# A change to a kernel

A Trainium2 kernel in Tile for eight cores. Each change is traced through the code before it is run; then its result is given, and at the end why.

## The inputs

From the reference program:

~~~python
kernel_name = 'mk_metaformer_d1_conv_nchw384_r4_7182b7'
~~~

The reference program's inputs, by name, type and shape, before any split over the cores:

~~~text
x: bfloat16 [32, 96, 56, 56]
L0_conv_Wf: bfloat16 [384, 96]
L0_conv_bf: bfloat16 [384]
L0_conv_Wv: bfloat16 [384, 96]
L0_conv_bv: bfloat16 [384]
L0_conv_Wp: bfloat16 [96, 384]
L0_conv_bp: bfloat16 [96]
L0_conv_sim_alpha: bfloat16 [1]
L0_conv_sim_beta: bfloat16 [1]
L0_ffn_W1: bfloat16 [384, 96]
L0_ffn_b1: bfloat16 [384]
L0_ffn_W2: bfloat16 [96, 384]
L0_ffn_b2: bfloat16 [96]
~~~

## The kernel

This version passes the check below.

~~~python
import ml_dtypes
import numpy as np
import concourse.bass as bass
import concourse.tile as tile
from concourse import mybir
from concourse.libnrt import PhysicalAddress, get_dma_mask_from_physical, logical_to_physical_core_id
BF = mybir.dt.bfloat16
F32 = mybir.dt.float32
F16 = mybir.dt.float16
I32 = mybir.dt.int32
I16 = mybir.dt.int16
AF = mybir.ActivationFunctionType
OP = mybir.AluOpType
X = mybir.AxisListType.X
NR = 8
NT = 1568
NQ = 784
TW = 112
GROUPS = list(range(8))
MAGIC = 0x5F3759DF
NTN = 8
B_AT = {6: [(0, 0.3)], 7: [(1, 0.3)], 8: [(2, 0.0), (3, 0.5)], 9: [(4, 0.0), (5, 0.5)], 10: [(6, 0.2), (7, 0.5)]}
C_AT = {8: [(0, 0.1)], 9: [(1, 0.1), (2, 0.4)], 10: [(3, 0.0), (4, 0.1), (5, 0.2)], 11: [(6, 0.0), (7, 0.5)]}
def input_shard_spec():
    return {"x": (None, None, "hbm", None)}
def _bf_table():
    cols = {}
    parts = []
    at = 0
    def put(name, arr):
        nonlocal at
        full = np.zeros((128, arr.shape[1]), np.float32)
        full[: arr.shape[0]] = arr
        cols[name] = (at, at + arr.shape[1])
        at += arr.shape[1]
        parts.append(full)
    put("ident", np.eye(128))
    pool = np.zeros((TW, 7, 16))
    for i in range(7):
        for k in range(TW):
            row, col = 4 * i + k // 28, k % 28
            pool[k, i, (row // 7) * 4 + col // 7] = 1.0
    put("pool", pool.reshape(TW, -1))
    head = np.zeros((128, 3, 8))
    for j in range(3):
        for p in range(128):
            head[p, j, (128 * j + p) // 48] = 1.0
    put("head", head.reshape(128, -1))
    sel = np.zeros((96, 255))
    sel[:, 127] = 1.0
    put("sel", sel)
    put("ones", np.ones((128, 128)))
    return np.concatenate(parts, 1).astype(ml_dtypes.bfloat16), cols
def _f32_table():
    ind1 = np.zeros((128, 76), np.float32)
    ind1[:76] = 1.0 / (76 * 96)
    ind2 = np.zeros((128, 96), np.float32)
    for o in range(95):
        for k in range(95):
            if o // 19 == k // 19:
                ind2[k, o] = 1.0 / (19 * 384)
    return np.concatenate([np.eye(128, dtype=np.float32), ind1, ind2, np.ones((128, 128), np.float32)], 1)
def _sel_table():
    t = np.zeros((8, NR, 2), np.float32)
    for p in range(8):
        for r in range(NR):
            img = 4 * r + p // 2
            g = img // 6
            lo = (4 * r) // 6
            if g < 5:
                t[p, r, g - lo] = 1.0
    return t.reshape(8, NR * 2)
def kernel(tc, ins, outs):
    nc = tc.nc
    out_d = outs[0]
    bft, bcol = _bf_table()
    cb_d = nc.inline_tensor(bft)
    cf_d = nc.inline_tensor(_f32_table())
    cs_d = nc.inline_tensor(_sel_table())
    one_d = nc.inline_tensor(np.ones((1, NT), ml_dtypes.bfloat16))
    scr = nc.dram_tensor("ln_scr", [2 * NR, 28, 56], BF, kind="Internal")
    recv = nc.dram_tensor("recv_buf", [NR, 8, 96, NT], BF, kind="Internal")
    pid_sp = nc.sync.partition_id()
    from contextlib import ExitStack
    with ExitStack() as es:
        es.enter_context(nc.allow_low_precision(reason="bf16 data"))
        es.enter_context(nc.allow_non_contiguous_dma(reason="small weights"))
        const = es.enter_context(tc.sbuf_pool(name="const", bufs=1))
        work = es.enter_context(tc.sbuf_pool(name="work", bufs=2))
        small = es.enter_context(tc.sbuf_pool(name="small", bufs=3))
        keep = es.enter_context(tc.sbuf_pool(name="keep", bufs=1))
        big = es.enter_context(tc.psum_pool(name="big", bufs=2))
        lps = es.enter_context(tc.psum_pool(name="lps", bufs=1))
        smp = es.enter_context(tc.psum_pool(name="smp", bufs=2))
        def bigt():
            return big.tile([128, 1024], F32, name="ps_big")
        def lt():
            return lps.tile([128, 1024], F32, name="ps_l")
        def trt():
            return smp.tile([128, 512], F32, name="ps_sm")[:].bitcast(BF)
        def smt():
            return smp.tile([128, 512], F32, name="ps_sm")
        cb = const.tile([128, bft.shape[1]], BF, name="cb")
        nc.sync.dma_start(out=cb[:], in_=cb_d[:, :])
        c = lambda n: cb[:, bcol[n][0]:bcol[n][1]]
        ident = c("ident")
        poolind = c("pool").rearrange("p (i m) -> p i m", m=16)
        headind = c("head").rearrange("p (j h) -> p j h", h=8)
        sel = c("sel")
        ones = c("ones")
        def load_x(r, after=None):
            xt = keep.tile([96, NT], BF, name=f"xt{r}")
            q = pid_sp // 2
            src = ins["x"][bass.ds(q + 4 * r, 1), :, :, :].rearrange("o c h w -> (o c) (h w)")
            if after is not None:
                nc.vector.tensor_copy(xt[0:1, 0:1], after[0:1, 0:1])
            nc.sync.dma_start(out=xt[:], in_=src)
            return xt
        xts = [None] * NR
        xts[0] = load_x(0)
        wf = const.tile([48, 8, 97], BF, name="wf")
        wv = const.tile([48, 8, 97], BF, name="wv")
        nc.sync.dma_start(out=wf[:, :, 0:96], in_=ins["L0_conv_Wf"][:, :].rearrange("(h p) c -> p h c", p=48))
        nc.scalar.dma_start(out=wf[:, :, 96], in_=ins["L0_conv_bf"][:].rearrange("(h p) -> p h", p=48))
        cf = const.tile([128, 128 + 76 + 96 + 128], F32, name="cf")
        nc.sync.dma_start(out=cf[:], in_=cf_d[:, :])
        identf, ind1, ind2, onesf = cf[:, 0:128], cf[:, 128:204], cf[:, 204:300], cf[:, 300:428]
        nc.sync.dma_start(out=wv[:, :, 0:96], in_=ins["L0_conv_Wv"][:, :].rearrange("(h p) c -> p h c", p=48))
        nc.scalar.dma_start(out=wv[:, :, 96], in_=ins["L0_conv_bv"][:].rearrange("(h p) -> p h", p=48))
        wp = const.tile([96, 384], BF, name="wp")
        nc.sync.dma_start(out=wp[:], in_=ins["L0_conv_Wp"][:, :])
        w1 = const.tile([76, 5, 96], BF, name="w1")
        nc.sync.dma_start(out=w1[:], in_=ins["L0_ffn_W1"][0:380, :].rearrange("(g p) c -> p g c", p=76))
        w2 = const.tile([96, 384], BF, name="w2")
        nc.sync.dma_start(out=w2[:], in_=ins["L0_ffn_W2"][:, :])
        W1T = const.tile([97, 384], BF, name="W1T")
        nc.scalar.dma_start(out=W1T[96:97, :], in_=ins["L0_ffn_b1"][:].unsqueeze(0))
        vec = const.tile([128, 4], BF, name="vec")
        nc.scalar.dma_start(out=vec[0:96, 0:1], in_=ins["L0_conv_bp"][:].unsqueeze(1))
        nc.scalar.dma_start(out=vec[0:96, 1:2], in_=ins["L0_ffn_b2"][:].unsqueeze(1))
        nc.scalar.dma_start(out=vec[:, 2:3], in_=ins["L0_conv_sim_alpha"][:].unsqueeze(0).to_broadcast([128, 1]))
        nc.scalar.dma_start(out=vec[:, 3:4], in_=ins["L0_conv_sim_beta"][:].unsqueeze(0).to_broadcast([128, 1]))
        selt = const.tile([128, NR * 2], F32, name="selt")
        nc.sync.dma_start(out=selt[:], in_=cs_d[bass.ds(pid_sp, 1), :].to_broadcast([128, NR * 2]))
        bp = const.tile([96, 1], F32, name="bp")
        nc.vector.tensor_copy(bp[:], vec[0:96, 0:1])
        b2 = const.tile([96, 1], F32, name="b2")
        nc.vector.tensor_copy(b2[:], vec[0:96, 1:2])
        alpha = const.tile([128, 1], F32, name="alpha")
        nc.vector.tensor_copy(alpha[:], vec[:, 2:3])
        hbeta = const.tile([128, 1], F32, name="hbeta")
        nc.vector.tensor_scalar(hbeta[:], vec[:, 3:4], 0.5, None, op0=OP.mult)
        NB = 2
        xnq = [const.tile([97, NT + 16], BF, name=f"xnq{i}") for i in range(NB)]
        xnT = [const.tile([112, 14 * 98 + 32], BF, name=f"xnT{i}") for i in range(NB)]
        sqb = [const.tile([128, 3, NT + 16], BF, name=f"sqb{i}") for i in range(1)]
        tnb = [const.tile([97, NT], BF, name=f"tnb{i}") for i in range(NTN)]
        bdb = [const.tile([97, 1032], BF, name=f"bdb{i}") for i in range(2)]
        pmb = [const.tile([128, 128], BF, name=f"pmb{i}") for i in range(2)]
        nc.gpsimd.memset(sqb[0][:, :, NT:], 0.0)
        for i in range(NB):
            nc.vector.memset(xnq[i][:, NT:], 0.0)
            nc.sync.dma_start(out=xnq[i][96:97, 0:NT], in_=one_d[:, :])
            nc.gpsimd.memset(xnT[i][:, 13 * 98:], 0.0)
            nc.gpsimd.memset(xnT[i][:, :].rearrange("p (a b) -> p a b", b=2)[:, 48:686:49, 1], 0.0)
        for i in range(2):
            nc.gpsimd.memset(bdb[i][:], 0.0)
            nc.gpsimd.memset(pmb[i][:, 96:], 0.0)
        for i in range(NTN):
            nc.sync.dma_start(out=tnb[i][96:97, :], in_=one_d[:, :])
        WfT = const.tile([97, 384], BF, name="WfT")
        Qm = const.tile([97, 8, 128], BF, name="Qm")
        MT = const.tile([97, 8, 97], BF, name="MT")
        W2T = const.tile([128, 3, 96], BF, name="W2T")
        def center(w, np_, ng, name):
            s = small.tile([np_, ng], F32, name=f"cs_{name}")
            nc.vector.tensor_reduce(s[:], w, axis=X, op=OP.add)
            nc.vector.tensor_scalar(s[:], s[:], -1.0 / 96, None, op0=OP.mult)
            nc.vector.tensor_tensor(w, w, s[:].unsqueeze(2).to_broadcast([np_, ng, 96]), op=OP.add)
        def prep_f():
            center(wf[:, :, 0:96], 48, 8, "wf")
            tr = trt()
            for h in range(8):
                nc.tensor.transpose(tr[0:97, h * 48:h * 48 + 48], wf[:, h, :], ident[0:48, 0:48])
            nc.scalar.copy(WfT[:], tr[0:97, 0:384])
            ps = bigt()
            for h in range(8):
                nc.tensor.matmul(ps[0:97, h * 128:h * 128 + 97], wf[:, h, :], wf[:, h, :], start=True, stop=True)
            nc.vector.memset(Qm[:, :, 97:], 0.0)
            nc.scalar.copy(Qm[:, :, 0:97], ps[0:97, :].rearrange("p (h c) -> p h c", h=8)[:, :, 0:97])
        def prep_v():
            center(wv[:, :, 0:96], 48, 8, "wv")
            tr = trt()
            for h in range(8):
                nc.tensor.transpose(tr[0:48, h * 96:h * 96 + 96], wp[:, h * 48:h * 48 + 48], ident[0:96, 0:96])
            wpT = const.tile([48, 8, 96], BF, name="wpT")
            nc.scalar.copy(wpT[:].rearrange("p h o -> p (h o)"), tr[0:48, 0:768])
            ps = bigt()
            for h in range(8):
                nc.tensor.matmul(ps[0:97, h * 128:h * 128 + 96], wv[:, h, :], wpT[:, h, :], start=True, stop=True)
            nc.gpsimd.memset(MT[:, :, 96:97], 0.0)
            nc.gpsimd.memset(MT[96:97, :, 96:97], 1.0)
            nc.scalar.copy(MT[:, :, 0:96], ps[0:97, :].rearrange("p (h c) -> p h c", h=8)[:, :, 0:96])
        def prep_ffn():
            rs1 = small.tile([76, 5], F32, name="rs1")
            nc.vector.tensor_reduce(rs1[:], w1[:], axis=X, op=OP.add)
            ps = smt()
            nc.tensor.matmul(ps[0:76, 0:5], ind1[0:76, :], rs1[:], start=True, stop=True)
            mn1 = small.tile([76, 5], F32, name="mn1")
            nc.vector.tensor_copy(mn1[:], ps[0:76, 0:5])
            z1 = work.tile([76, 5, 96], F32, name="z1", bufs=1)
            nc.vector.tensor_tensor(z1[:], w1[:], mn1[:].unsqueeze(2).to_broadcast([76, 5, 96]), op=OP.subtract)
            s1 = const.tile([76, 5, 96], BF, name="s1w")
            nc.scalar.activation(s1[:], z1[:], AF.Sign)
            center(s1[:], 76, 5, "w1")
            tr = trt()
            for g in range(5):
                nc.tensor.transpose(tr[0:96, g * 76:g * 76 + 76], s1[:, g, :], ident[0:76, 0:76])
            nc.scalar.copy(W1T[0:96, 0:380], tr[0:96, 0:380])
            nc.vector.memset(W1T[0:96, 380:384], 0.0)
            rs2 = small.tile([96, 1], F32, name="rs2")
            nc.vector.tensor_reduce(rs2[:], w2[:], axis=X, op=OP.add)
            ps = smt()
            nc.tensor.matmul(ps[0:96, 0:1], ind2[0:96, :], rs2[:], start=True, stop=True)
            mn2 = small.tile([96, 1], F32, name="mn2")
            nc.vector.tensor_scalar(mn2[:], ps[0:96, 0:1], -1.0, None, op0=OP.mult)
            s2 = const.tile([96, 384], BF, name="s2w")
            nc.scalar.activation(s2[:], w2[:], AF.Sign, bias=mn2[:])
            tr = trt()
            for j in range(3):
                nc.tensor.transpose(tr[:, j * 96:j * 96 + 96], s2[:, j * 128:j * 128 + 128], ident[0:96, 0:96])
            nc.scalar.copy(W2T[:].rearrange("p j o -> p (j o)"), tr[:, 0:288])
            nc.vector.memset(W2T[:, :, 95:96], 0.0)
        def rsqrt(v, shape, name, out=None):
            n = shape
            y = small.tile(n, F32, name=f"rq_y{name}")
            a = small.tile(n, F32, name=f"rq_a{name}")
            full = tuple(slice(None) for _ in n)
            vi, yi = v.bitcast(I32), y[full].bitcast(I32)
            nc.vector.tensor_scalar(yi, vi, 1, None, op0=OP.logical_shift_right)
            nc.vector.tensor_scalar(yi, yi, -1.0, float(MAGIC), op0=OP.mult, op1=OP.add)
            for it in range(2):
                nc.vector.tensor_tensor(a[full], y[full], y[full], op=OP.mult)
                nc.vector.scalar_tensor_tensor(a[full], a[full], -0.5, v, op0=OP.mult, op1=OP.mult)
                dst = y[full] if (it == 0 or out is None) else out
                nc.vector.scalar_tensor_tensor(dst, a[full], 1.5, y[full], op0=OP.add, op1=OP.mult)
            return y
        def ln_stats(srcs, slots, eps, eng, nm):
            n = 28 * len(srcs)
            sqs = []
            for src in srcs:
                sq = work.tile([96, NT], BF, name="lnsq")
                if eng is None:
                    nc.vector.tensor_tensor(sq[:, 0:1120], src[:, 0:1120], src[:, 0:1120], op=OP.mult)
                    nc.gpsimd.tensor_tensor(sq[:, 1120:], src[:, 1120:], src[:, 1120:], op=OP.mult)
                elif eng is nc.scalar:
                    nc.scalar.activation(sq[:], src, AF.Square)
                else:
                    eng.tensor_tensor(sq[:], src, src, op=OP.mult)
                sqs.append(sq[:])
            st = smt()
            for c0, group in ((56, sqs), (0, srcs)):
                for k, src in enumerate(group):
                    for j in range(28):
                        R = 28 * k + j
                        nc.tensor.matmul(st[:, c0:c0 + 56], sel[0:96, 127 - R:255 - R], src[:, j * 56:j * 56 + 56],
                                         start=R == 0, stop=R == n - 1)
            m2 = small.tile([n, 56], F32, name="m2")
            nc.scalar.activation(m2[:], st[0:n, 0:56], AF.Square, scale=1.0 / 96)
            v = small.tile([n, 56], F32, name="var")
            nc.vector.scalar_tensor_tensor(v[:], st[0:n, 56:112], 1.0 / 96, m2[:], op0=OP.mult, op1=OP.subtract)
            nc.vector.tensor_scalar(v[:], v[:], 0.0, eps, op0=OP.max, op1=OP.add)
            rb = small.tile([n, 56], BF, name="rbf")
            rsqrt(v[:], [n, 56], "ln", out=rb[:])
            for k, slot in enumerate(slots):
                nc.sync.dma_start(out=scr[slot, :, :], in_=rb[28 * k:28 * k + 28, :])
        def ln_load(slot, nm):
            bc = work.tile([96, NT], BF, name="lnbc" + nm, bufs=3 if nm == "a" else 2)
            nc.sync.dma_start(out=bc[:], in_=scr[slot, :, :].rearrange("a b -> (a b)").unsqueeze(0).to_broadcast([96, NT]))
            return bc
        def mm784(ps, M, lhsT, rhs, **kw):
            nc.tensor.matmul(ps[0:M, 0:512], lhsT, rhs[:, 0:512], **kw)
            nc.tensor.matmul(ps[0:M, 512:784], lhsT, rhs[:, 512:784], **kw)
        def local_max(pm, np_, name):
            m = small.tile([np_, 1], F32, name=f"lm_{name}")
            nc.vector.tensor_reduce(m[:], pm, axis=X, op=OP.max)
            ps = smt()
            nc.tensor.transpose(ps[0:1, 0:np_], m[:], identf[0:np_, 0:np_])
            o = keep.tile([1, 1], F32, name=f"lmo_{name}")
            nc.vector.tensor_reduce(o[:], ps[0:1, 0:np_], axis=X, op=OP.max)
            return o
        e1 = [keep.tile([1, 8, 1], F32, name=f"e1_{r}") for r in range(NR)]
        e2 = [keep.tile([1, 8, 1], F32, name=f"e2_{r}") for r in range(NR)]
        SG1 = keep.tile([128, 5], F32, name="SG1")
        SG2 = keep.tile([128, 5], F32, name="SG2")
        tts, y2s, hs = [None] * NR, [None] * NR, [None] * NR
        bc1, bc2, a1out, rns = [None] * NR, [None] * NR, [None] * NR, [None] * NR
        def stage_a0(rs, eng=nc.gpsimd):
            ln_stats([xts[r][:] for r in rs], [2 * r for r in rs], 1e-6, eng, "a")
        def stage_a1(r):
            xt = xts[r]
            bc = bc1[r]
            xq = xnq[r % NB]
            v = lambda a: a.rearrange("c (a q b) -> c q a b", q=2, b=28)
            for q in range(2):
                nc.vector.tensor_tensor(xq[0:96, q * NQ:(q + 1) * NQ].rearrange("c (a b) -> c a b", b=28),
                                        v(xt[:])[:, q], v(bc[:])[:, q], op=OP.mult)
            yield
            xT = xnT[r % NB]
            tr = bigt()[:].bitcast(BF)
            for i in range(14):
                o = (i // 7) * 1024 + (i % 7) * 98
                nc.tensor.transpose(tr[:, o:o + 97], xq[0:97, i * TW:i * TW + 128], ident[0:97, 0:97])
            nc.scalar.copy(xT[:, 0:14 * 98].rearrange("p (q i c) -> p q i c", q=2, c=98)[:, :, :, 0:97],
                           tr[0:112, :].rearrange("p (q f) -> p q f", q=2)[:, :, 0:686]
                           .rearrange("p q (i c) -> p q i c", c=98)[:, :, :, 0:97])
            yield
            ps = smt()
            for q in range(2):
                for i in range(7):
                    k = (7 * q + i) * 98
                    nc.tensor.matmul(ps[:, q * 16:q * 16 + 16], xT[:, k:k + 128], poolind[0:112, i, :],
                                     start=i == 0, stop=i == 6)
            xp = small.tile([97, 32], BF, name="xp")
            nc.scalar.activation(xp[:], ps[0:97, 0:32], AF.Copy, scale=1.0 / 49)
            yield
            ps = smt()
            for h in range(8):
                nc.tensor.matmul(ps[:, h * 32:h * 32 + 32], Qm[:, h, :], xp[:], start=True, stop=True)
            gs = small.tile([97, 8, 32], F32, name="gs")
            nc.scalar.copy(gs[:].rearrange("p h m -> p (h m)"), ps[0:97, 0:256])
            yield
            prod = small.tile([97, 32, 8], BF, name="prod")
            nc.vector.tensor_tensor(prod[:].rearrange("p m h -> p h m"), gs[:],
                                    xp[:].unsqueeze(1).to_broadcast([97, 8, 32]), op=OP.mult)
            ps = smt()
            for q in range(2):
                nc.tensor.matmul(ps[:, q:q + 1], prod[:, q * 16:q * 16 + 16, :].rearrange("p m h -> p (m h)"),
                                 ones[0:97, 0:1], start=True, stop=True)
            yield
            ssq = small.tile([128, 2], F32, name="ssq")
            nc.vector.tensor_scalar(ssq[:], ps[:, 0:2], 1e-24, None, op0=OP.max)
            rs = rsqrt(ssq[:], [128, 2], "g")
            yield
            D = small.tile([128, 2, 128], F32, name="D")
            for q in range(2):
                nc.vector.tensor_scalar(D[:, q, :], identf, rs[:, q:q + 1], alpha[:], op0=OP.mult, op1=OP.mult)
            ps = smt()
            nc.tensor.matmul(ps[:, 0:256], onesf, D[:].rearrange("p q k -> p (q k)"), start=True, stop=True)
            gt = small.tile([97, 32, 8], mybir.dt.float16, name="gt")
            nc.vector.tensor_tensor(gt[:], gs[:].rearrange("p h m -> p m h"),
                                    ps[0:97, 0:256].rearrange("p (m h) -> p m h", h=8), op=OP.mult)
            a1out[r] = (xp, gt)
            yield
        def stage_a1d(r):
            sq = sqb[0]
            xq = xnq[r % NB]
            for j in range(3):
                for s in range(2):
                    ps = bigt()
                    mm784(ps, 128, WfT[:, j * 128:(j + 1) * 128], xq[0:97, s * NQ:(s + 1) * NQ], start=True, stop=True)
                    nc.scalar.activation(sq[:, j, s * NQ:(s + 1) * NQ], ps[:, 0:784], AF.Square)
                    yield
            ps = smt()
            for i in range(14):
                for j in range(3):
                    nc.tensor.matmul(ps[:, i * 8:i * 8 + 8], sq[:, j, i * TW:i * TW + 128], headind[:, j, :],
                                     start=j == 0, stop=j == 2)
            nv = small.tile([112, 112], F32, name="nv")
            nc.vector.tensor_scalar(nv[:], ps[0:112, 0:112], 1e-24, None, op0=OP.max)
            rn = rsqrt(nv[:], [112, 112], "n")
            rns[r] = rn[:]
            yield
        def stage_a2(r):
            xp, gt = a1out[r]
            rn = rns[r]
            xq, xT, xt = xnq[r % NB], xnT[r % NB], xts[r]
            tt = tts[r] = xt
            mx = small.tile([112, 14, 8], F32, name="mx")
            mks = []
            for q in range(2):
                L = lt()
                for i in range(7):
                    k = (7 * q + i) * TW
                    nc.tensor.matmul(L[:, i * 128:i * 128 + 128], xq[0:97, k:k + 128],
                                     gt[:, q * 16:q * 16 + 16, :].rearrange("p m h -> p (m h)"), start=True, stop=True)
                Lv = L[0:112, 0:896].rearrange("p (i m h) -> p i m h", m=16, h=8)
                mq = mx[:, 7 * q:7 * q + 7, :]
                nc.vector.tensor_reduce(mq, Lv.rearrange("p i m h -> p i h m"), axis=X, op=OP.max)
                mk = work.tile([112, 7, 16, 8], BF, name="mk")
                nc.vector.tensor_tensor(mk[:], Lv, mq.unsqueeze(2).to_broadcast([112, 7, 16, 8]), op=OP.is_equal)
                mks.append(mk)
                yield
            co = small.tile([112, 112], F32, name="co")
            nc.vector.tensor_tensor(co[:], mx[:].rearrange("p i h -> p (i h)"), rn, op=OP.mult)
            th = small.tile([112, 112], F32, name="th")
            nc.scalar.activation(th[:], co[:], AF.Tanh, scale=0.5, bias=hbeta[0:112, :])
            sim = small.tile([112, 14, 8], BF, name="sim")
            nc.vector.tensor_scalar(sim[:].rearrange("p i h -> p (i h)"), th[:], 0.5, 0.5, op0=OP.mult, op1=OP.add)
            Ss = []
            for q in range(2):
                S = work.tile([112, 7, 16, 8], BF, name="S")
                nc.vector.tensor_tensor(
                    S[:], mks[q][:], sim[:, 7 * q:7 * q + 7, :].unsqueeze(2).to_broadcast([112, 7, 16, 8]), op=OP.mult)
                Ss.append(S[:].rearrange("p i m h -> p i (m h)"))
            yield
            v = lambda a: a.rearrange("c (a q b) -> c q a b", q=2, b=28)
            STs = []
            for q in range(2):
                Sf = Ss[q]
                ps = smt()
                for i in range(7):
                    k = (7 * q + i) * 98
                    nc.tensor.matmul(ps[:, 0:128], xT[:, k:k + 128], Sf[:, i, :], start=i == 0, stop=i == 6)
                bdv = bdb[q][:].rearrange("p (h k) -> p h k", k=129)[:, :, 0:128].rearrange("p h (m e) -> p h m e", e=8)[:, :, :, 0]
                nc.vector.tensor_tensor(bdv, ps[0:97, 0:128].rearrange("p (m h) -> p h m", h=8),
                                        xp[:, q * 16:q * 16 + 16].unsqueeze(1).to_broadcast([97, 8, 16]), op=OP.add)
                tr = lt()[:].bitcast(BF)
                for i in range(7):
                    nc.tensor.transpose(tr[:, i * TW:i * TW + TW], Sf[:, i, :], ident[0:112, 0:112])
                ST = work.tile([128, NQ], BF, name="ST")
                nc.scalar.copy(ST[:], tr[:, 0:NQ])
                STs.append(ST)
                yield
            for q in range(2):
                ST, bd = STs[q], bdb[q]
                ps = smt()
                for h in range(8):
                    nc.tensor.matmul(ps[:, 0:97], bd[:, h * 128:h * 128 + 128], MT[:, h, :], start=h == 0, stop=h == 7)
                ri = small.tile([128, 1], F32, name="ri")
                nc.vector.reciprocal(ri[:], ps[:, 96:97])
                pm = pmb[q]
                nc.scalar.activation(pm[:, 0:96], ps[:, 0:96], AF.Copy, scale=ri[:])
                ps = lt()
                xv = v(xt[:])[:, q]
                nc.tensor.matmul(ps[0:96, 0:512], pm[:, 0:96], ST[:, 0:512], start=True, stop=False)
                nc.tensor.matmul(ps[0:96, 0:504], ident[0:96, 0:96], xv[:, 0:18], start=False, stop=False)
                nc.tensor.matmul(ps[0:96, 504:512], ident[0:96, 0:96], xv[:, 18, 0:8], start=False, stop=True)
                nc.tensor.matmul(ps[0:96, 512:784], pm[:, 0:96], ST[:, 512:784], start=True, stop=False)
                nc.tensor.matmul(ps[0:96, 512:532], ident[0:96, 0:96], xv[:, 18, 8:28], start=False, stop=False)
                nc.tensor.matmul(ps[0:96, 532:784], ident[0:96, 0:96], xv[:, 19:28], start=False, stop=True)
                nc.scalar.activation(xv, ps[0:96, 0:784].rearrange("c (a b) -> c a b", b=28), AF.Identity, bias=bp[:])
                yield
        def stage_l2(r):
            ln_stats([tts[r][:]], [2 * r + 1], 1e-5, None, "b")
            bc2[r] = ln_load(2 * r + 1, "b")
        def stage_a3(r, cc):
            tt = tts[r]
            bc = bc2[r]
            tn = tnb[r % NTN]
            nc.gpsimd.tensor_tensor(tn[0:96, :], tt[:], bc[:], op=OP.mult)
            yield
            pm = small.tile([128, 6], F32, name="pm1")
            for s in range(2):
                for j in range(3):
                    ps = bigt()
                    mm784(ps, 128, W1T[:, j * 128:(j + 1) * 128], tn[:, s * NQ:(s + 1) * NQ], start=True, stop=True)
                    nc.vector.tensor_reduce(pm[:, 2 * j + s:2 * j + s + 1], ps[:, 0:784], axis=X, op=OP.max,
                                            apply_absolute_value=True)
                    yield
            o = local_max(pm[:], 128, f"a{r}")
            inc = cc.remote_dma_broadcast_einops(e1[r][:], o[:], remote_sem=cc.sems[r], repeat="R p f -> S p R f")
            cc.wait_inc(cc.sems[r], inc, acquire=[e1[r][:]])
            yield
        def group_scale(g, e, SG, name):
            pieces = []
            lo, hi = 12 * g, 12 * g + 12
            for r in range(NR):
                a, b = max(lo, 8 * r), min(hi, 8 * r + 8)
                if a < b:
                    pieces.append((r, a - 8 * r, b - 8 * r))
            t = small.tile([1, 4], F32, name=f"gm_{name}")
            for k, (r, a, b) in enumerate(pieces):
                nc.vector.tensor_reduce(t[:, k:k + 1], e[r][:, a:b, 0], axis=X, op=OP.max)
            gm = small.tile([1, 4], F32, name=f"gs_{name}")
            nc.vector.tensor_reduce(gm[:, 0:1], t[:, 0:len(pieces)], axis=X, op=OP.max)
            nc.vector.tensor_scalar(gm[:, 1:2], gm[:, 0:1], 1e-5, None, op0=OP.add)
            nc.vector.tensor_scalar(gm[:, 2:3], gm[:, 0:1], 1e-30, None, op0=OP.max)
            rc = small.tile([1, 2], F32, name=f"gr_{name}")
            nc.vector.reciprocal(rc[:], gm[:, 1:3])
            nc.vector.tensor_scalar(rc[:, 1:2], rc[:, 1:2], 128.0 - 1e-5, None, op0=OP.mult)
            sc = small.tile([1, 1], F32, name=f"gc_{name}")
            nc.vector.scalar_tensor_tensor(sc[:], rc[:, 0:1], 128.0, rc[:, 1:2], op0=OP.mult, op1=OP.min)
            ps = smt()
            nc.tensor.matmul(ps[:, 0:1], onesf[0:1, :], sc[:], start=True, stop=True)
            nc.vector.tensor_copy(SG[:, g:g + 1], ps[:, 0:1])
        def round_scale(r, SG, name):
            lo, hi = (4 * r) // 6, (4 * r + 3) // 6
            if lo == hi:
                return SG[:, lo:lo + 1]
            t = small.tile([128, 1], F32, name=f"rsc_{name}")
            nc.vector.tensor_scalar(t[:], SG[:, lo:lo + 1], selt[:, 2 * r:2 * r + 1], None, op0=OP.mult)
            if hi < 5:
                nc.vector.scalar_tensor_tensor(t[:], SG[:, hi:hi + 1], selt[:, 2 * r + 1:2 * r + 2], t[:],
                                               op0=OP.mult, op1=OP.add)
            return t[:]
        def stage_b(r, cc):
            s1 = round_scale(r, SG1, "b")
            tn = tnb[r % NTN]
            y2 = keep.tile([96, NT], BF, name=f"y2_{r}")
            y2s[r] = y2
            pm = small.tile([96, 2], F32, name="pm2")
            for s in range(2):
                hq = work.tile([128, 3, NQ], BF, name="hq")
                for j in range(3):
                    ps = bigt()
                    mm784(ps, 128, W1T[:, j * 128:(j + 1) * 128], tn[:, s * NQ:(s + 1) * NQ], start=True, stop=True)
                    nc.scalar.activation(hq[:, j, :], ps[:, 0:784], AF.Gelu, scale=s1)
                    yield
                ps = bigt()
                for j in range(3):
                    mm784(ps, 96, W2T[:, j, :], hq[:, j, :], start=j == 0, stop=j == 2)
                if r < 4:
                    nc.scalar.activation(y2[:, s * NQ:(s + 1) * NQ], ps[0:96, 0:784], AF.Identity, bias=b2[:])
                else:
                    nc.vector.tensor_scalar(y2[:, s * NQ:(s + 1) * NQ], ps[0:96, 0:784], b2[:], None, op0=OP.add)
                nc.vector.tensor_reduce(pm[:, s:s + 1], y2[:, s * NQ:(s + 1) * NQ], axis=X, op=OP.max,
                                        apply_absolute_value=True)
                yield
            o = local_max(pm[:], 96, f"b{r}")
            sem = cc.sems[NR + r]
            inc = cc.remote_dma_broadcast_einops(e2[r][:], o[:], remote_sem=sem, repeat="R p f -> S p R f")
            cc.wait_inc(sem, inc, acquire=[e2[r][:]])
            yield
        def stage_c(r, cc):
            s2 = round_scale(r, SG2, "c")
            ot = y2s[r]
            nc.vector.tensor_scalar(ot[:], y2s[r][:], s2[0:96], None, op0=OP.mult)
            (nc.gpsimd if r < 5 else nc.vector).tensor_tensor(ot[:], ot[:], tts[r][:], op=OP.add)
            sem = cc.sems[2 * NR + r]
            for arm in tc.SwitchCoreId([mybir.EngineType.Pool], n=128):
                rank = arm.logical % 8
                pa0 = None
                me = arm.pa
                root = PhysicalAddress.from_phys(logical_to_physical_core_id(arm.logical - rank), node_id=arm.node_id_4)
                if rank:
                    mask = get_dma_mask_from_physical(me.phys, root.phys)
                    cc.remote_dma(recv[r, rank, :, :], ot[:], remote_sem=sem, pid=root.pnc, routing_id=root.rid,
                                  dma_engine_mask=mask)
                else:
                    tot = 0
                    for k in range(1, 8):
                        ph = logical_to_physical_core_id(arm.logical + k)
                        tot += bin(get_dma_mask_from_physical(ph, me.phys)).count("1")
                    cc.wait_inc(sem, tot, acquire=[recv[r, :, :, :]])
            dst = out_d[4 * r, :, 0:28, :].rearrange("c h w -> c (h w)")
            nc.sync.dma_start(out=dst, in_=ot[:], cond=pid_sp == 0)
            for k in range(1, 8):
                img, half = 4 * r + k // 2, k % 2
                dst = out_d[img, :, 28 * half:28 * half + 28, :].rearrange("c h w -> c (h w)")
                nc.sync.dma_start(out=dst, in_=recv[r, k, :, :], cond=pid_sp == 0)
        with tc.collective(replica_groups=[GROUPS], sems=3 * NR,
                           shared_outs=[*[e[:] for e in e1], *[e[:] for e in e2], recv[:, :, :, :]]) as cc:
            def weave(gens):
                live = [[g[0], 0, g[1], g[2] if len(g) > 2 else 0.0] for g in gens]
                while live:
                    live.sort(key=lambda t: t[3] + (1 - t[3]) * t[1] / t[2])
                    t = live[0]
                    try:
                        next(t[0])
                        t[1] += 1
                    except StopIteration:
                        live.remove(t)
            def chain(*gs):
                for g in gs:
                    yield from g()
            scaled = set()
            def later_b(b):
                for g in sorted({(4 * b) // 6, min((4 * b + 3) // 6, 4)}):
                    if ("1", g) not in scaled:
                        scaled.add(("1", g))
                        group_scale(g, e1, SG1, "1")
                yield
                yield from stage_b(b, cc)
            def later_c(b):
                for g in sorted({(4 * b) // 6, min((4 * b + 3) // 6, 4)}):
                    if ("2", g) not in scaled:
                        scaled.add(("2", g))
                        group_scale(g, e2, SG2, "2")
                stage_c(b, cc)
                yield
            def sched(t):
                gens, dense = [], []
                if 0 <= t - 1 < NR:
                    gens.append((stage_a2(t - 1), 7))
                if 0 <= t < NR:
                    gens.append((stage_a1(t), 7))
                weave(gens)
                if 3 <= t + 1 < NR:
                    bc1[t + 1] = ln_load(2 * t + 2, "a")
                if 0 <= t - 1 < NR:
                    stage_l2(t - 1)
                if 0 <= t < NR:
                    dense.append((stage_a1d(t), 7))
                if 0 <= t - 2 < NR:
                    dense.append((stage_a3(t - 2, cc), 9, 0.6))
                for r, at in B_AT.get(t, []):
                    dense.append((later_b(r), 11, at))
                for r, at in C_AT.get(t, []):
                    dense.append((later_c(r), 1, at))
                weave(dense)
            stage_a0([0], nc.vector)
            bc1[0] = ln_load(0, "a")
            prep_f()
            for r in range(1, 4):
                xts[r] = load_x(r)
            stage_a0([1], nc.scalar)
            stage_a0([2, 3], nc.scalar)
            for r in range(1, 3):
                bc1[r] = ln_load(2 * r, "a")
            prep_v()
            for r in range(4, NR):
                xts[r] = load_x(r, bc1[0])
            for t in range(12):
                sched(t)
                if t == 0:
                    prep_ffn()
                if t == 1:
                    stage_a0([4, 5])
                if t == 2:
                    stage_a0([6, 7])
~~~

## The check

Each version is built for the chip and then run in the instruction-level simulator with its race detector on. The run must end, and the outputs must be finite and agree with the reference within bounds. A version can fail by a data race, a semaphore race, a deadlock, NaN or inf, wrong values, a read of memory that it has not written, or a refusal by the build. The simulator fills memory that was never written with NaN and refuses most reads of bytes that still belong to an earlier tile. Tile gives a tile its slot at its first write; tiles of one tag take their slots in the order in which the code first writes them, while other ready work may be reordered; a deadlock over slots is found when the kernel is built. The race detector takes semaphore waits and drains, with what follows from them, as order. Queue order serves between TensorE's matmuls and transposes, except in the row-tile case below; on another engine it does not order a compute instruction's write after an earlier compute instruction's read, whatever the distance. It also counts as data races, when nothing orders them, two engines on one PSUM bank and 32-partition quadrant, reads included; two matmuls from different row tiles of one tiling mode into one bank and quadrant; and two Pool instructions in which different Q7 cores both read or both write the same 16 partitions, the cores being counted from each operand's start partition. A wait on an engine's compute instruction covers its earlier compute instructions. Most reads of SBUF or PSUM bytes last written under another tensor's name are refused, padding included.

## Change 1, to the kernel above

~~~diff
--- before.py
+++ after.py
@@ -19,8 +19,9 @@
 GROUPS = list(range(8))
 MAGIC = 0x5F3759DF
 NTN = 8
-B_AT = {6: [(0, 0.3)], 7: [(1, 0.3)], 8: [(2, 0.0), (3, 0.5)], 9: [(4, 0.0), (5, 0.5)], 10: [(6, 0.2), (7, 0.5)]}
-C_AT = {8: [(0, 0.1)], 9: [(1, 0.1), (2, 0.4)], 10: [(3, 0.0), (4, 0.1), (5, 0.2)], 11: [(6, 0.0), (7, 0.5)]}
+B_AT = {6: [(0, 0.5)], 7: [(1, 0.5)], 8: [(2, 0.3)], 9: [(3, 0.0), (4, 0.3), (5, 0.6)], 10: [(6, 0.0), (7, 0.4)]}
+C_AT = {8: [(0, 0.1)], 9: [(1, 0.1), (2, 0.3)], 10: [(3, 0.1), (4, 0.3), (5, 0.5)], 11: [(6, 0.0), (7, 0.5)]}
+PEB = 7
 def input_shard_spec():
     return {"x": (None, None, "hbm", None)}
 def _bf_table():
@@ -78,6 +79,10 @@
     cf_d = nc.inline_tensor(_f32_table())
     cs_d = nc.inline_tensor(_sel_table())
     one_d = nc.inline_tensor(np.ones((1, NT), ml_dtypes.bfloat16))
+    rs_np = np.zeros((28, 28, 96), np.float32)
+    for j in range(28):
+        rs_np[j, j] = 1.0
+    rs_d = nc.inline_tensor(rs_np.reshape(28, -1).astype(ml_dtypes.bfloat16))
     scr = nc.dram_tensor("ln_scr", [2 * NR, 28, 56], BF, kind="Internal")
     recv = nc.dram_tensor("recv_buf", [NR, 8, 96, NT], BF, kind="Internal")
     pid_sp = nc.sync.partition_id()
@@ -150,6 +155,8 @@
         nc.vector.tensor_copy(alpha[:], vec[:, 2:3])
         hbeta = const.tile([128, 1], F32, name="hbeta")
         nc.vector.tensor_scalar(hbeta[:], vec[:, 3:4], 0.5, None, op0=OP.mult)
+        rowsel = const.tile([28, 28, 96], BF, name="rowsel")
+        nc.sync.dma_start(out=rowsel[:].rearrange("p a b -> p (a b)"), in_=rs_d[:, :])
         NB = 2
         xnq = [const.tile([97, NT + 16], BF, name=f"xnq{i}") for i in range(NB)]
         xnT = [const.tile([112, 14 * 98 + 32], BF, name=f"xnT{i}") for i in range(NB)]
@@ -272,6 +279,8 @@
             nc.vector.tensor_scalar(v[:], v[:], 0.0, eps, op0=OP.max, op1=OP.add)
             rb = small.tile([n, 56], BF, name="rbf")
             rsqrt(v[:], [n, 56], "ln", out=rb[:])
+            if not slots:
+                return rb
             for k, slot in enumerate(slots):
                 nc.sync.dma_start(out=scr[slot, :, :], in_=rb[28 * k:28 * k + 28, :])
         def ln_load(slot, nm):
@@ -442,13 +451,26 @@
                 nc.scalar.activation(xv, ps[0:96, 0:784].rearrange("c (a b) -> c a b", b=28), AF.Identity, bias=bp[:])
                 yield
         def stage_l2(r):
+            if r >= PEB:
+                rb = ln_stats([tts[r][:]], [], 1e-5, nc.vector, "b")
+                tn = tnb[r % NTN]
+                for s in range(2):
+                    ps = bigt()
+                    for j in range(14):
+                        o = 56 * j if j < 9 else 512 + 56 * (j - 9)
+                        nc.tensor.matmul(ps[0:96, o:o + 56], rowsel[:, 14 * s + j, :], rb[:], start=True, stop=True)
+                    for lo, hi, o in ((0, 504, 0), (504, 784, 512)):
+                        nc.vector.tensor_tensor(tn[0:96, s * NQ + lo:s * NQ + hi], tts[r][:, s * NQ + lo:s * NQ + hi],
+                                                ps[0:96, o:o + hi - lo], op=OP.mult)
+                return
             ln_stats([tts[r][:]], [2 * r + 1], 1e-5, None, "b")
             bc2[r] = ln_load(2 * r + 1, "b")
         def stage_a3(r, cc):
             tt = tts[r]
             bc = bc2[r]
             tn = tnb[r % NTN]
-            nc.gpsimd.tensor_tensor(tn[0:96, :], tt[:], bc[:], op=OP.mult)
+            if r < PEB:
+                nc.gpsimd.tensor_tensor(tn[0:96, :], tt[:], bc[:], op=OP.mult)
             yield
             pm = small.tile([128, 6], F32, name="pm1")
             for s in range(2):
@@ -528,28 +550,30 @@
             nc.vector.tensor_scalar(ot[:], y2s[r][:], s2[0:96], None, op0=OP.mult)
             (nc.gpsimd if r < 5 else nc.vector).tensor_tensor(ot[:], ot[:], tts[r][:], op=OP.add)
             sem = cc.sems[2 * NR + r]
+            gather(r, cc, ot, sem, [k for k in range(1, 8) if r < NR - 1 or k < 4])
+            dst = out_d[4 * r, :, 0:28, :].rearrange("c h w -> c (h w)")
+            nc.sync.dma_start(out=dst, in_=ot[:], cond=pid_sp == 0)
+        def gather(r, cc, src, sem, ranks):
+            lo, hi = ranks[0], ranks[-1] + 1
             for arm in tc.SwitchCoreId([mybir.EngineType.Pool], n=128):
                 rank = arm.logical % 8
-                pa0 = None
                 me = arm.pa
                 root = PhysicalAddress.from_phys(logical_to_physical_core_id(arm.logical - rank), node_id=arm.node_id_4)
-                if rank:
+                if rank in ranks:
                     mask = get_dma_mask_from_physical(me.phys, root.phys)
-                    cc.remote_dma(recv[r, rank, :, :], ot[:], remote_sem=sem, pid=root.pnc, routing_id=root.rid,
+                    cc.remote_dma(recv[r, rank, :, :], src[:], remote_sem=sem, pid=root.pnc, routing_id=root.rid,
                                   dma_engine_mask=mask)
-                else:
+                elif rank == 0:
                     tot = 0
-                    for k in range(1, 8):
+                    for k in ranks:
                         ph = logical_to_physical_core_id(arm.logical + k)
                         tot += bin(get_dma_mask_from_physical(ph, me.phys)).count("1")
-                    cc.wait_inc(sem, tot, acquire=[recv[r, :, :, :]])
-            dst = out_d[4 * r, :, 0:28, :].rearrange("c h w -> c (h w)")
-            nc.sync.dma_start(out=dst, in_=ot[:], cond=pid_sp == 0)
-            for k in range(1, 8):
+                    cc.wait_inc(sem, tot, acquire=[recv[r, lo:hi, :, :]])
+            for k in ranks:
                 img, half = 4 * r + k // 2, k % 2
                 dst = out_d[img, :, 28 * half:28 * half + 28, :].rearrange("c h w -> c (h w)")
                 nc.sync.dma_start(out=dst, in_=recv[r, k, :, :], cond=pid_sp == 0)
-        with tc.collective(replica_groups=[GROUPS], sems=3 * NR,
+        with tc.collective(replica_groups=[GROUPS], sems=3 * NR + 1,
                            shared_outs=[*[e[:] for e in e1], *[e[:] for e in e2], recv[:, :, :, :]]) as cc:
             def weave(gens):
                 live = [[g[0], 0, g[1], g[2] if len(g) > 2 else 0.0] for g in gens]
@@ -561,9 +585,9 @@
                         t[1] += 1
                     except StopIteration:
                         live.remove(t)
-            def chain(*gs):
+            def chain(gs):
                 for g in gs:
-                    yield from g()
+                    yield from g
             scaled = set()
             def later_b(b):
                 for g in sorted({(4 * b) // 6, min((4 * b + 3) // 6, 4)}):
@@ -588,17 +612,23 @@
                 weave(gens)
                 if 3 <= t + 1 < NR:
                     bc1[t + 1] = ln_load(2 * t + 2, "a")
-                if 0 <= t - 1 < NR:
+                if 0 <= t - 1 < NR - 1:
                     stage_l2(t - 1)
                 if 0 <= t < NR:
                     dense.append((stage_a1d(t), 7))
-                if 0 <= t - 2 < NR:
-                    dense.append((stage_a3(t - 2, cc), 9, 0.6))
-                for r, at in B_AT.get(t, []):
-                    dense.append((later_b(r), 11, at))
+                if 0 <= t - 2 < NR - 1:
+                    dense.append((stage_a3(t - 2, cc), 9, 0.6 if t < NR else 0.0))
+                bs = B_AT.get(t, [])
+                if bs:
+                    dense.append((chain([later_b(r) for r, _ in bs]), 11 * len(bs), bs[0][1]))
                 for r, at in C_AT.get(t, []):
                     dense.append((later_c(r), 1, at))
                 weave(dense)
+                if t == NR:
+                    stage_l2(t - 1)
+                    for _ in stage_a3(t - 1, cc):
+                        pass
+                    gather(NR - 1, cc, tts[NR - 1], cc.sems[3 * NR], [4, 5, 6, 7])
             stage_a0([0], nc.vector)
             bc1[0] = ln_load(0, "a")
             prep_f()
~~~

### Trace

1. Hunks in order.
   - `B_AT`, `C_AT`: new placement of stages b and c; `PEB = 7`: the round threshold in `stage_l2` and `stage_a3`.
   - `rs_np`, `rs_d`, `rowsel` [28, 28, 96] bf16: a new constant and one load.
   - `ln_stats` returns `rb` when `slots` is empty.
   - `stage_l2` for r = 7: `rowsel` matmuls into two `ps_big` tiles, VectorE products into `tnb[7]`.
   - `stage_a3`: the Pool product only for r < 7.
   - `gather` split out of `stage_c`, with a rank list; `sems=3 * NR + 1`.
   - `chain` takes generators; `sched` runs the b stages in series and moves round 7's l2 and a3 to the end of t = 8, with an early gather of `tts[7]`.

2. Placement: does any `group_scale` read an `e1` or `e2` before its exchange is written into the program? Group g covers entries 12g to 12g+11, eight per round. Group 0 needs rounds 0 and 1, group 3 rounds 4 and 5, group 4 rounds 6 and 7. `stage_a3(r)` runs at t = r+2 for r ≤ 6, and round 7 at the end of t = 8. b(0) at t = 6 needs e1[0..1], done at t = 3; b(4) and b(5) at t = 9 need e1[3..5], done at t = 7; b(6) at t = 10 needs e1[6] and e1[7], both at t = 8. For c: c(0) at t = 8 needs b(0), b(1) (t = 6, 7). c(1) and c(2) at t = 9 need b(2) from t = 8 at the latest. c(3) to c(5) at t = 10 need b(3) to b(5), all at t = 9. c(6), c(7) at t = 11 need b(6), b(7) from t = 10. Every producer lies in an earlier tick.

3. Is any round dropped or run twice? The l2 line takes `t - 1 < 7`, so at t = 8 it skips round 7, and `if t == NR` runs it once. The a3 line takes `t - 2 < 7`; t = 8 gives round 6, t = 9 gives none, and the tail gives round 7 once. `stage_a2(7)` runs in the first weave of t = 8, so `tts[7]` is set and fully written before the tail.

4. `rowsel` space and contents. 28·96·2 = 5376 bytes per partition. A rough sum: const about 74.2 KB, keep 51.3 KB, work 43.6 KB, small 25 KB, near 194 KB in all; the Trainium skill gives about 208 KiB usable per trn2 partition, so about 19 KB remains. `rs_np[j, j] = 1.0` sets partition j, block j, all 96 columns, so lhsT `rowsel[:, R, :]` copies row R of `rb` to 96 partitions. All 28 partitions are loaded.

5. The product for r = 7. `ln_stats` with one source has n = 28; `eng` is `nc.vector`, which takes the last branch and writes all of `sq`. `rsqrt(..., out=rb[:])` writes all [28, 56] of `rb` on its second trip. For s = 0: j = 0 writes columns 0:56, j = 8 writes 448:504, j = 9 writes 512:568, j = 13 writes 736:792. No output straddles the bank edge at 512. For s = 1, row 14+j starts at token 784 + 56j, which matches `s * NQ`.

6. Does `start=True` on each matmul spoil its neighbours? The Trainium skill's PSUM page says that `first_mm` clears the bits of the bank and quadrants, not the data. Each group is one matmul, so nothing adds onto a cleared bit. The reads are 0:504 and 512:792, exactly the written columns. All fourteen matmuls have K = 28 starting at partition 0, hence one row tile. VectorE takes one PSUM input and one SBUF input, within its limit. The dependence on the matmuls, and the reuse of the two `ps_big` slots, are tracked on pool tiles.

7. `tnb[7]`: rows 0:96 are written by four VectorE pieces 0:504, 504:784, 784:1288, 1288:1568; row 96 is the ones load. With `NTN = 8` it has no other owner. In `stage_a3(7)`, `bc2[7]` is None, but its only use is under `if r < PEB`. The arithmetic is the same bf16 reciprocal root times the same data.

8. The early gather sends `tts[7]`, not the sum: is the output wrong for ranks 4 to 7? These are images 28 + k//2 = 30 and 31. In `_sel_table`, img // 6 = 5 and `if g < 5` leaves zeros. In `round_scale(7)`, lo = 4 and hi = 5, the hi term is skipped, and t = SG·0 = 0. So `ot` = y2·0 + tts, which equals `tts[7]` for finite y2. The rows go to the same images and halves as before, and c(7) covers ranks 1 to 3 plus rank 0's local store. All eight parts are covered.

9. Semaphores. `cc.sems[24]` exists with 25 entries and only ranks 4 to 7 raise it; rank 0 waits for the sum of their mask bits. `cc.sems[23]` is raised by ranks 1 to 3 and awaited for those three. For r < 7 the list is 1..7 as before. Neither semaphore gets increments from the other transfer, so no wait can be met by the wrong ones.

10. `acquire=[recv[r, lo:hi, :, :]]` covers 1:8, 1:4 or 4:8, and the SP reads use only those k. Slice 0 loses its acquire, but nothing reads it. Later writes to `tts[7]`: none; c(7) writes `y2`. Non-zero cores skip the conditional stores.

11. Could the early wait block the Pool for ever? On rank 0 it follows the sends and the wait of e1[7] in the program. Ranks 4 to 7 reach their send after the same earlier exchanges, none of which needs rank 0's later work. Ranks 1 to 3 now have an arm with no instruction. The switch's handling of an empty arm is not printed; the lines give no conflict.

12. Slots under `chain`: the b stages now run one after another, so `hq` and `pm2` have fewer simultaneous holders. Each `ps_big` and `ps_sm` tile in a generator is filled and drained before its yield. A `ps_sm` first write held up by `e1` or `e2` waits only for exchanges written earlier. `gather` is defined after `stage_c`, but in the enclosing scope before any call.

13. Weighing: no step ended in a fault. The riskiest new access is the early send of `tts[7]` as the final result of images 30 and 31; `if g < 5:` in `_sel_table` and the separate `cc.sems[3 * NR]` close it. What remains is the empty arm and the unprinted scheduling of the collective. The forecast is that the version passes.

Verdict before the run: it passes the check (chance of passing: 83 in 100).

### Result

The version passed the check.

## Why change 1 passed

A near version deadlocked:

~~~text
concourse.bass_interp.DeadlockException: Deadlock detected!
Tile hq_4741 (needed by I-4745, InstActivation from kernel.py::530) is waiting for a slot of tag 'hq' (without tag= or offset=, a tile's tag is its name) of pool 'work' (bufs=2); all of that tag's slots are held by hq_4712, hq_4734.
Tile ps_big_4754 (needed by I-4755, InstMatmult from kernel.py::291) is waiting for a slot of tag 'ps_big' (without tag= or offset=, a tile's tag is its name) of pool 'big' (bufs=2); all of that tag's slots are held by ps_big_4742, ps_big_4750.
If the tiles on a line above must be live at the same time, raise bufs= for their tag or give some of them another tag.
[cut]
~~~

From that version to this one:

~~~diff
--- before.py
+++ after.py
@@ -586,7 +586,7 @@
                     except StopIteration:
                         live.remove(t)
-            def chain(*gs):
+            def chain(gs):
                 for g in gs:
-                    yield from g()
+                    yield from g
             scaled = set()
             def later_b(b):
@@ -619,6 +619,7 @@
                 if 0 <= t - 2 < NR - 1:
                     dense.append((stage_a3(t - 2, cc), 9, 0.6 if t < NR else 0.0))
-                for r, at in B_AT.get(t, []):
-                    dense.append((later_b(r), 11, at))
+                bs = B_AT.get(t, [])
+                if bs:
+                    dense.append((chain([later_b(r) for r, _ in bs]), 11 * len(bs), bs[0][1]))
                 for r, at in C_AT.get(t, []):
                     dense.append((later_c(r), 1, at))
~~~

The tightest place is tick t = 9, where `B_AT` now lists three b stages: `(3, 0.0), (4, 0.3), (5, 0.6)`. Each `stage_b` keeps an `hq` tile over several yields, from its first Gelu write until the `W2T` matmuls, and tag `hq` has two slots. The rule comes from the check's text and the message: a tile takes its slot at its first write, in code order within a tag, so a third tile waits for an earlier one to be released.

The near version wove the three stages separately. By the weave's keys, b(3) is in its second `hq` and b(4) opens its second when b(5) opens its first, before b(3)'s `W2T` matmuls are issued. The message shows this: `hq_4741` waits while `hq_4712` and `hq_4734` hold both slots. Likely `ps_big_4742` and `ps_big_4750` are b(5)'s first two Gelu inputs, undrainable without `hq_4741`. `ps_big_4754` then waits, and the matmuls that would release an `hq` need later `ps_big` tiles.

`dense.append((chain([later_b(r) for r, _ in bs]), ...))`, with `yield from g`, puts one b stage at a time into the weave, so one `hq` is open in code order. The kernel before the change wove at most two b stages per tick, which fit two slots.

On a chip. No chip run of this version is shown, and a pass in the simulator leaves that open.

The trace in hindsight. The forecast was right. Step 12 decided it: the b stages run "one after another", but it did not count the three stages of t = 9 against two `hq` slots, and step 13 put the greatest risk elsewhere.

One false statement, in step 12: "Each `ps_big` and `ps_sm` tile in a generator is filled and drained before its yield". In `stage_a1` the `ps_sm` tile holding the `prod` sums is filled before a yield and read by `ssq` after it.

Step 11 rested on the unprinted handling of an empty arm. The pass settles that for the simulator. Its worry about a blocked Pool has no ground: `cc.wait_inc` by default only declares the count and holds no engine.

To carry over. When a schedule change weaves more generators into one tick, count for each pool tag how many tiles stay open across yields and compare that with `bufs`. Here three woven b stages would have met two `hq` slots, and serial chaining kept one open.
